# A change to a kernel

A Trainium2 kernel in raw Bass. Each change is traced through the code before it is run; then its result is given, and at the end why.

## The inputs

The reference program's inputs, by name, type and shape:

~~~text
x: float32 [1, 256, 256]
ctx_1024: float32 [1, 4096, 256]
mask_BxS2_bf1: bool [1, 4096]
L0_xattn_ln_x_g: float32 [256]
L0_xattn_ln_x_b: float32 [256]
L0_xattn_ln_l_g: float32 [256]
L0_xattn_ln_l_b: float32 [256]
L0_xattn_qn_g: float32 [64]
L0_xattn_kn_g: float32 [64]
L0_xattn_Wq: float32 [256, 1024]
L0_xattn_Wkv: float32 [256, 2048]
L0_xattn_Wout: float32 [1024, 256]
L0_xattn_bout: float32 [256]
L0_attn_Wq: float32 [256, 256]
L0_attn_bq: float32 [256]
L0_attn_Wk: float32 [256, 256]
L0_attn_bk: float32 [256]
L0_attn_Wv: float32 [256, 256]
L0_attn_bv: float32 [256]
L0_attn_Wo: float32 [256, 256]
L0_attn_bo: float32 [256]
L0_attn_Wfc: float32 [256, 256]
L0_attn_bfc: float32 [256]
L0_attn_proj: float32 [44, 16]
L0_ffn_Wg: float32 [256, 8]
L0_ffn_W1: float32 [8, 256, 1024]
L0_ffn_b1: float32 [8, 1024]
L0_ffn_W2: float32 [8, 1024, 256]
L0_ffn_b2: float32 [8, 256]
L0_ffn_Ws1: float32 [256, 1024]
L0_ffn_bs1: float32 [1024]
L0_ffn_Ws2: float32 [1024, 256]
L0_ffn_bs2: float32 [256]
~~~

## The kernel

This version passes the check below. Parts that the changes do not touch are left out, as marked.

~~~python
from contextlib import ExitStack
import concourse.bass as bass
from concourse import mybir
ALU = mybir.AluOpType
ACT = mybir.ActivationFunctionType
AX_X = mybir.AxisListType.X
F32 = mybir.dt.float32
F32R = mybir.dt.float32r
U32 = mybir.dt.uint32
P = 128
D = 256
KD = D // P
# ... lines 13 to 15 left out
CT = NCTX // P
NT = CT + QT
H = 16
DH = 64
INNER = H * DH
NPASS = H // 4
NU = NT // 2
STEPS = NPASS * NT
GT = 4
NG = CT // GT
LN_EPS = 1e-5
RMS_FLOOR = 1e-8
# ... lines 28 to 40 left out
class Turn:
    def __init__(self, c, per, i=None, ring=None):
        self.c, self.per, self.i, self.ring = c, per, i, ring or per
    def __add__(self, k):
        return Turn(self.c + k, self.per, self.i, self.ring)
# ... lines 46 to 49 left out
    def slot(self):
        return self.c % self.ring
    @property
    def lap(self):
        c = self.c // self.ring
        return c if self.i is None else self.i * (self.per // self.ring) + c
# ... lines 56 to 64 left out
class PerformerWeights:
    def __init__(self, hold, sem):
        self.w = {name: hold(name, [P, KD, D]) for name in ("Wq", "Wk", "Wv", "Wo", "Wfc")}
        self.columns = {name: hold(name, [P, KD]) for name in ("bq", "bk", "bo")}
        self.spread = {name: hold(name, [P, D]) for name in ("bv", "bfc")}
# ... lines 70 to 75 left out
class ExpertWeights:
    def __init__(self, keep, sem):
        self.keep = keep
        self.w1_raw, self.w2_raw = [keep("w1_raw0", [P, KD, F])], [keep("w2_raw0", [P, FT, D])]
# ... lines 80 to 83 left out
    def rest(self, stay):
        self.w1_raw.append(stay("w1_raw1", [P, KD, F]))
        self.w2_raw.append(stay("w2_raw1", [P, FT, D]))
        self.w1_first = stay("w1_first", [P, KD, 2, F], F32R)
        self.w2_first = stay("w2_first", [P, FT, 2, D], F32R)
# ... lines 89 to 92 left out
def perceiver_kernel(nc, a, out):
    with ExitStack() as outer:
        def sem(name):
            return outer.enter_context(nc.semaphore(name))
        def keep(name, shape, dt=F32):
            return outer.enter_context(nc.sbuf_tensor(name, shape, dt))
        x_res = keep("x_res", [P, QT, D])
        ident = keep("ident", [P, P])
        ones = keep("ones", [P, P])
        neg_half = keep("neg_half", [P, QT * H])
        fw = PerformerWeights(lambda name, shape, dt=F32: keep("f_" + name, shape, dt), sem)
        ew = ExpertWeights(keep, sem)
        attention(nc, sem, a, x_res, ident, ones, neg_half, fw, ew)
        with ExitStack() as scope:
            ew.rest(lambda name, shape, dt=F32: scope.enter_context(nc.sbuf_tensor(name, shape, dt)))
            performer(nc, sem, a, x_res, ident, neg_half, fw, ew)
            experts(nc, sem, a, x_res, ident, neg_half, ew)
        store_result(nc, sem, out, x_res)
def part_products(nc, out, stationary, moving, kd=KD):
    terms = [(k, s, m) for k in range(kd) for s, m in ((0, 0), (0, 1), (1, 0))]
    for n, (k, s, m) in enumerate(terms):
        last = nc.tensor.matmul(out, stationary(k, s), moving(k, m), start=n == 0, stop=n == len(terms) - 1)
    return last
def attention(nc, sem, a, x_res, ident, ones, neg_half, fw, ew):
    V_RING = 6
    P_RING = 4
    with ExitStack() as ctx:
        def ring(n, name, shape, dt=F32):
            return [ctx.enter_context(nc.sbuf_tensor(f"{name}{b}", shape, dt)) for b in range(n)]
        xn = ring(1, "xn", [P, NT, KD, 2, P], F32R)[0]
        tile_mask, mask_raw = ring(1, "tile_mask", [P, NT])[0], ring(1, "mask_raw", [P, CT], mybir.dt.uint8)[0]
        minus_bound, bound = ring(1, "minus_bound", [P, 1])[0], ring(1, "bound", [P, DH + 2])[0]
# ... lines 125 to 131 stand in the diff
        affine = ring(2, "affine", [P, KD, 2, P])
        wq_raw = ring(1, "wq_raw", [P, KD, D])[0]
        wq = ring(1, "wq", [P, KD, 2, D], F32R)[0]
        q_sq, qn = ring(1, "q_sq", [P, 2 * 4, DH])[0], ring(1, "qn", [P, QT, 2, P])[0]
        q_ss, q_rms = ring(1, "q_ss", [P, 2 * 4])[0], ring(1, "q_rms", [P, 2 * 4])[0]
# ... lines 137 to 147 stand in the diff
        heads_out = ring(1, "heads_out", [P, 2, NQ])[0]
# ... lines 149 to 159 stand in the diff
        z_first, z_second, zt_done, affine_done, xn_hi, xn_lo = (
            sem("z_first"), sem("z_second"), sem("zt_done"), sem("affine_done"), sem("xn_hi"), sem("xn_lo"))
        wq_in, wq_hi, wq_lo, col_done, mask_done, bound_done = (
            sem("wq_in"), sem("wq_hi"), sem("wq_lo"), sem("col_done"), sem("mask_done"), sem("bound_done"))
        q_done, q_sq_done, q_ss_done, q_rms_done, qn_done = (
            sem("q_done"), sem("q_sq_done"), sem("q_ss_done"), sem("q_rms_done"), sem("qn_done"))
# ... lines 166 to 173 stand in the diff
        block = ctx.enter_context(nc.Block())
# ... lines 175 to 187 stand in the diff
        def query_pair(t, stage):
            return (NU - 3 if t == 1 else (t - 1) * NU + 9) + stage
        @block.sync
# ... lines 191 to 197 stand in the diff
            def load_wout(g):
                sp.dma_start(wout[:], a["L0_xattn_Wout"][g * D:(g + 1) * D, :].rearrange("(j p) n -> p j n", p=P)).then_inc(wout_in, 16)
# ... lines 200 to 213 stand in the diff
                for name, tile in fw.columns.items():
                    sp.dma_start(tile[:], a["L0_attn_" + name].rearrange("(k p) -> p k", p=P)).then_inc(fw.bias_in, 16)
            for name, tile in fw.spread.items():
                sp.dma_start(tile[:], a["L0_attn_" + name].partition_broadcast(P)).then_inc(fw.bias_in, 16)
            sp.dma_start(ew.w1_raw[0][:], a["ffn_W1"][0].rearrange("(k p) f -> p k f", p=P)).then_inc(ew.w1_in[0], 16)
            sp.dma_start(ew.w2_raw[0][:], a["ffn_W2"][0].rearrange("(t p) n -> p t n", p=P)).then_inc(ew.w2_in[0], 16)
            sp.dma_start(ew.b1[:], a["ffn_b1"]).then_inc(ew.b1_in, 16)
            sp.wait_ge(fw.blocks_zeroed, 1)
            for h in range(H // KD):
                sp.dma_start(fw.proj_bd[DHP * h:DHP * (h + 1), h, :], a["L0_attn_proj"]).then_inc(fw.proj_in, 16)
            for g in range(1, NPASS):
                sp.wait_ge(wq_lo, g)
                load_queries(g)
                sp.wait_ge(w_lo, g)
                load_weights(g)
                if g >= 2:
                    sp.wait_ge(y_done, g - 1)
                    load_wout(g - 1)
            sp.wait_ge(y_done, NPASS - 1)
# ... lines 233 to 249 stand in the diff
                if u:
                    pe.wait_ge(affine_done, u)
                for k in range(KD):
                    for i in range(2):
                        last = nc.tensor.transpose(zt_ps(k)[:, i * P:(i + 1) * P], z[u % 2][:, i, k * P:(k + 1) * P], ident[:])
                last.then_inc(zt_done, 1)
            def project_q(t):
                if t == 0:
                    pe.wait_ge(xn_lo, 1)
                elif t == 1:
                    pe.wait_ge(affine_done, NU)
# ... lines 261 to 263 left out
                for j in range(QT):
                    last = part_products(nc, q_ps(t, j), lambda k, s: xn[:, j, k, s, :], lambda k, s: wq[:, k, s, :])
                last.then_inc(q_done, 1)
            def transpose_q(t):
                pe.wait_ge(qn_done, t + 1)
                for i in range(2):
# ... lines 270 to 285 stand in the diff
                    pe.wait_ge(exp_done, 2 * (n - 1))
                for j in range(2):
# ... lines 288 to 294 stand in the diff
            def weight_v(n):
                g, t = n // NT, n % NT
                if t == 0:
                    pe.wait_ge(qt_lo, g + 1)
                pe.wait_ge(exp_done, 2 * n + 2)
                for j in range(2):
                    for c in range(2):
                        last = nc.tensor.matmul(o_ps[g % 2][c * DH:(c + 1) * DH, j, :], v[n % V_RING][:, j, c, :],
                                                probs[n % P_RING][:, j, c, :], start=t == 0 and j == 0,
                                                stop=t == NT - 1 and j == 1, skip_group_check=True)
                last.then_inc(pv_done, 1)
            def totals(g):
                pe.wait_ge(sum_done, 2 * (g + 1) * NT)
                pe.wait_ge(kept_done, g + 1)
                for j in range(2):
                    for c in range(2):
                        last = nc.tensor.matmul(o_ps[g % 2][c * DH:(c + 1) * DH, j, :], ones[:, 0:DH], probs_sum[g % 2][:, j, c, :],
                                                start=True, stop=True)
                last.then_inc(totals_done, 1)
            def project_out(g):
                pe.wait_ge(wout_in, 16 * (g + 1))
                pe.wait_ge(out_kept, 2 * (g + 1))
                for i in range(QT):
                    for j in range(2):
                        last = nc.tensor.matmul(o_ps[g % 2][:, i, :], heads_out[:, j, i * P:(i + 1) * P], wout[:, j, :],
# ... lines 320 to 342 stand in the diff
                    if m == query_pair(t, 1):
                        transpose_q(t)
                if m + 3 < NU:
                    transpose_z(m + 3)
                for n in (e - 2, e - 1):
                    if exists(n):
# ... lines 349 to 351 left out
                for n in (e, e + 1):
                    if exists(n):
# ... lines 354 to 357 left out
        def _(act):
            act.dma_start(wq_raw[:], wq_view(a)[0]).then_inc(wq_in, 16)
            for s in range(2):
                act.dma_start(w_raw[:, :, s * D:(s + 1) * D], wkv_view(a)[0, s]).then_inc(w_in, 16)
            with nc.allow_non_contiguous_dma(reason="a vector onto partitions"):
                for n, name in enumerate(("ln_l_g", "ln_l_b", "ln_x_g", "ln_x_b")):
                    act.dma_start(gains[:, n // 2, n % 2, :], a["L0_xattn_" + name].rearrange("(k p) -> p k", p=P)).then_inc(gains_in, 16)
                for n, name in enumerate(("qn_g", "kn_g")):
                    act.dma_start(gq[:, n, :], a["L0_xattn_" + name].partition_broadcast(P)).then_inc(gq_in, 16)
                    for c in range(2):
                        act.dma_start(gq_col[c * DH:(c + 1) * DH, n:n + 1], a["L0_xattn_" + name].rearrange("(p o) -> p o", o=1)).then_inc(gq_in, 16)
            act.dma_start(mask_raw[:], a["mask_BxS2_bf1"]).then_inc(mask_in, 16)
            def center(u):
# ... lines 371 to 373 left out
                nc.scalar.activation(z[u % 2][:, 0, :], source(u)[:, 0, :], ACT.Identity,
                                     scale=rstd[u % 2][:, 0:1], bias=mean_off[u % 2][:]).then_inc(z_first, 1)
            def gain(u):
                which = 0 if u == 0 else 1
                act.wait_ge(zt_done, u + 1)
                if u >= 2:
                    act.wait_ge(xn_lo, u - 1)
                for k in range(KD):
                    last = nc.scalar.activation(affine[u % 2][:, k].rearrange("p i n -> p (i n)"), zt_ps(k), ACT.Identity,
                                                scale=gains[:, which, 0, k:k + 1], bias=gains[:, which, 1, k:k + 1])
                last.then_inc(affine_done, 1)
                act.wait_ge(affine_done, u + 1)
                nc.scalar.activation(xn[:, 2 * u:2 * u + 2, :, 0, :].rearrange("p i k n -> p k i n"), affine[u % 2][:], ACT.Copy).then_inc(xn_hi, 1)
            def queries_hi(t):
# ... lines 388 to 390 left out
                nc.scalar.activation(wq[:, :, 0, :], wq_raw[:], ACT.Copy).then_inc(wq_hi, 1)
            def square_q(t):
                act.wait_ge(q_done, t + 1)
                nc.scalar.activation(q_sq[:].rearrange("p h d -> p (h d)"), o_ps[t % 2][:].rearrange("p i q -> p (i q)"), ACT.Square,
                                     scale=DH ** -0.5).then_inc(q_sq_done, 1)
# ... lines 396 to 425 stand in the diff
                    act.wait_ge(y_done, g)
                nc.scalar.activation(heads_out[:], o_ps[g % 2][:], ACT.Copy).then_inc(kept_done, 1)
            def weights_hi(g):
                act.wait_ge(w_in, 32 * (g + 1))
                nc.scalar.activation(w_quad[g % 2][:, :, 0, :], w_raw[:], ACT.Copy).then_inc(w_hi, 1)
            act.wait_ge(gains_in, 64)
            center(0)
            weights_hi(0)
            center(1)
            gain(0)
            queries_hi(0)
# ... lines 437 to 446 stand in the diff
            keep_qt(0)
            center(3)
            act.wait_ge(bound_done, 1)
            for m in range(STEPS // 2 + 1):
                e = 2 * m
                for n in (e - 2, e - 1):
                    if exists(n):
                        weights(n)
                for t in range(1, NPASS):
                    if m == query_pair(t, 2):
                        keep_qt(t)
# ... lines 458 to 470 stand in the diff
                if m + 4 < NU:
                    center(m + 4)
                for t in range(1, NPASS):
                    if m == query_pair(t, -3):
                        queries_hi(t)
                    if m == query_pair(t, 0):
                        square_q(t)
                if m % NU == NU - 6 and m // NU < NPASS - 1:
                    weights_hi(m // NU + 1)
            keep_sums(NPASS - 1)
        @block.vector
        def _(dve):
# ... lines 483 to 486 left out
                dve.wait_ge(own, count[0])
            def statistics(u):
                b = u % 2
                if u == 0:
# ... lines 491 to 497 stand in the diff
                dve.wait_ge(stats_done, u + 1)
                if u >= 2:
                    dve.wait_ge(z_first, u - 1)
                    dve.wait_ge(z_second, u - 1)
# ... lines 502 to 504 left out
            def offset(u):
                b = u % 2
                dve.wait_ge(root_done, u + 1)
                if u >= 2:
                    dve.wait_ge(z_first, u - 1)
                nc.vector.scalar_tensor_tensor(mean_off[b][:], mean_var[b][:, 0, 0:1], -1.0, rstd[b][:, 0:1], ALU.mult, ALU.mult).then_inc(off_done, 1)
            def center(u):
# ... lines 512 to 514 left out
                nc.vector.tensor_scalar(z[b][:, 1, :], source(u)[:, 1, :], mean_var[b][:, 1, 0:1], rstd[b][:, 1:2],
                                        ALU.subtract, ALU.mult).then_inc(z_second, 1)
            def rest(u):
                dve.wait_ge(xn_hi, u + 1)
                tiles = xn[:, 2 * u:2 * u + 2].rearrange("p i k s n -> p k i s n")
                nc.vector.tensor_tensor(tiles[:, :, :, 1, :], affine[u % 2][:], tiles[:, :, :, 0, :].bitcast(F32), ALU.subtract).then_inc(xn_lo, 1)
            def mean_square_q(t):
                dve.wait_ge(q_sq_done, t + 1)
                nc.vector.reduce_sum(q_ss[:], q_sq[:], AX_X).then_inc(q_ss_done, 1)
            def scale_q(t):
                dve.wait_ge(q_rms_done, t + 1)
                nc.vector.scalar_tensor_tensor(qn[:].rearrange("p j i (c d) -> p (j i c) d", d=DH),
                                               q_rms[:].unsqueeze(2).to_broadcast([P, 2 * 4, DH]), 1.0 / RMS_FLOOR,
                                               o_ps[t % 2][:].rearrange("p j (h d) -> p (j h) d", d=DH), ALU.min, ALU.mult).then_inc(qn_done, 1)
            def qt_rest(t):
# ... lines 530 to 543 stand in the diff
                if n:
                    dve.wait_ge(sum_done, 2 * n + c - 1)
                seen, total = tile_mask[:, t:t + 1], probs_sum[g % 2][:, :, c, :]
                if t == 0:
                    if g >= 2:
                        dve.wait_ge(totals_done, g - 1)
# ... lines 550 to 563 stand in the diff
                    dve.wait_ge(out_kept, 2 * g)
                nc.vector.reciprocal(inverse[:, j, :], o_ps[g % 2][:, j, :]).then_inc(inverse_done, 1)
                dve.wait_ge(inverse_done, 2 * g + j + 1)
                nc.vector.tensor_tensor(heads_out[:, j, :], heads_out[:, j, :], inverse[:, j, :], ALU.mult).then_inc(out_kept, 1)
            def add_out(g):
                dve.wait_ge(y_done, g + 1)
# ... lines 570 to 575 stand in the diff
            statistics(1)
            offset(1)
            center(1)
# ... lines 579 to 583 left out
            nc.vector.scalar_tensor_tensor(gqk_col[:], gq_col[:, 0:1], DH ** -0.5, gq_col[:, 1:2], ALU.mult, ALU.mult).then_inc(col_done, 1)
            link(nc.vector.scalar_tensor_tensor(gqk[:], gq[:, 0, :], DH ** -0.5, gq[:, 1, :], ALU.mult, ALU.mult))
            nc.vector.memset(tile_mask[:, 0:QT], 1.0)
            dve.wait_ge(mask_in, 16)
            nc.vector.tensor_copy(tile_mask[:, QT:NT], mask_raw[:]).then_inc(mask_done, 1)
# ... lines 589 to 601 stand in the diff
            nc.vector.tensor_scalar(minus_bound[:], bound[:, DH + 1:DH + 2], 0.0, -1.0, ALU.max, ALU.mult).then_inc(bound_done, 1)
            qt_rest(0)
            dve.wait_ge(mask_done, 1)
            for m in range(STEPS // 2 + 1):
# ... lines 606 to 611 left out
                if exists(e - 2):
                    add_weights(e - 2, 0)
                if m + 2 < NU:
                    rest(m + 2)
# ... lines 616 to 638 stand in the diff
                if m == 2:
                    dve.wait_ge(bout_in, 16)
                    dve.wait_ge(z_first, 1)
                    dve.wait_ge(z_second, 1)
                    nc.vector.tensor_tensor(x_res[:], x_res[:], bout[:].unsqueeze(1).to_broadcast([P, QT, D]), ALU.add).then_inc(bout_added, 1)
# ... lines 644 to 649 left out
            for j in range(2):
                normalise(NPASS - 1, j)
            add_out(NPASS - 1)
# ... lines 653 to 663 stand in the diff
                                        ALU.subtract).then_inc(w_lo, 1)
            def root_of(u):
                pool.wait_ge(aggr_done, u + 1)
                if u == 0:
                    nc.gpsimd.tensor_scalar(var_eps[u % 2][:], mean_var[u % 2][:, :, 1], 1.0 + LN_EPS, LN_EPS ** 2, ALU.mult, ALU.add).then_inc(eps_done, 1)
# ... lines 669 to 671 left out
                if u >= 2:
                    pool.wait_ge(z_first, u - 1)
                    pool.wait_ge(z_second, u - 1)
                nc.gpsimd.tensor_tensor(rstd[u % 2][:], var_eps[u % 2][:], neg_half[:, 0:2], ALU.pow).then_inc(root_done, 1)
            def queries_lo(t):
                pool.wait_ge(wq_hi, t + 1)
                nc.gpsimd.tensor_tensor(wq[:, :, 1, :], wq_raw[:], wq[:, :, 0, :].bitcast(F32), ALU.subtract).then_inc(wq_lo, 1)
            def root_q(t):
                pool.wait_ge(q_ss_done, t + 1)
                nc.gpsimd.tensor_tensor(q_rms[:], q_ss[:], neg_half[:, 0:8], ALU.pow).then_inc(q_rms_done, 1)
            nc.gpsimd.memset(neg_half[:], -0.5).then_inc(const_done, 1)
            nc.gpsimd.memset(ident[:], 0.0).then_inc(ident_zeroed, 1)
            pool.wait_ge(ident_zeroed, 1)
            nc.gpsimd.affine_select(out=ident[:], in_=ident[:], compare_op=ALU.not_equal, fill=1.0,
# ... lines 686 to 688 left out
            root_of(1)
            weights_lo(0)
            queries_lo(0)
# ... lines 692 to 711 stand in the diff
                    if m == query_pair(t, 0):
                        root_q(t)
                if m % NU == NU - 5 and m // NU < NPASS - 1:
                    weights_lo(m // NU + 1)
# ... lines 716 to 723 left out
def row_norm(nc, dve, own, eps_done, root_done, src, dst, stats, mean_var, var_eps, rstd):
    for j in range(QT):
        last = nc.vector.bn_stats(stats[:, j, :], src[:, j, :])
# ... lines 727 to 729 left out
        last = nc.vector.bn_aggr(mean_var[:, j, :], stats[:, j, :])
# ... lines 731 to 734 left out
    for j in range(QT):
        last = nc.vector.tensor_scalar(dst[:, j, :], src[:, j, :], mean_var[:, j, 0:1], rstd[:, j:j + 1],
                                       ALU.subtract, ALU.mult)
    return last
def performer(nc, sem, a, x_res, ident, neg_half, fw, ew):
    HH = H // KD
    with ExitStack() as ctx:
        def sb(name, shape, dt=F32):
            return ctx.enter_context(nc.sbuf_tensor("f_" + name, shape, dt))
        w, columns, spread = fw.w, fw.columns, fw.spread
        stats, mean_var, var_eps, rstd = sb("stats", [P, QT, 6]), sb("mean_var", [P, QT, 2]), sb("var_eps", [P, QT]), sb("rstd", [P, QT])
        z, zt = sb("z", [P, QT, D]), sb("zt", [P, KD, NQ])
# ... lines 747 to 759 left out
        y = sb("y", [P, QT, D])
        ps = ctx.enter_context(nc.psum_tensor("f_ps", [P, 8, 512], F32))
        own, eps_done, root_done, z_done, zt_done, zt_kept = (
            sem("f_own"), sem("f_eps_done"), sem("f_root_done"), sem("f_z_done"), sem("f_zt_done"), sem("f_zt_kept"))
        qk_done, v_done, qk_kept, qk_lo, v_kept, proj_scaled = (
            sem("f_qk_done"), sem("f_v_done"), sem("f_qk_kept"), sem("f_qk_lo"), sem("f_v_kept"), sem("f_proj_scaled"))
        exponents_done, key_top, key_top_all = sem("f_exponents_done"), sem("f_key_top"), sem("f_key_top_all")
        less_done, exp_done, feats_done = sem("f_less_done"), sem("f_exp_done"), sem("f_feats_done")
# ... lines 768 to 771 left out
        block = ctx.enter_context(nc.Block())
        @block.sync
        def _(sp):
            sp.dma_start(ew.w1_raw[1][:], a["ffn_W1"][1].rearrange("(k p) f -> p k f", p=P)).then_inc(ew.w1_in[1], 16)
            sp.dma_start(ew.w2_raw[1][:], a["ffn_W2"][1].rearrange("(t p) n -> p t n", p=P)).then_inc(ew.w2_in[1], 16)
        @block.gpsimd
        def _(pool):
            pool.wait_ge(eps_done, 1)
            nc.gpsimd.tensor_tensor(rstd[:], var_eps[:], neg_half[:, 0:QT], ALU.pow).then_inc(root_done, 1)
# ... lines 781 to 783 left out
            nc.gpsimd.tensor_tensor(ew.w1_first[:, :, 1, :], ew.w1_raw[0][:], ew.w1_first[:, :, 0, :].bitcast(F32),
                                    ALU.subtract).then_inc(ew.w1_lo, 1)
        @block.tensor
        def _(pe):
# ... lines 788 to 805 left out
            last.then_inc(v_done, 1)
# ... lines 807 to 809 left out
            pe.wait_ge(v_kept, 1)
# ... lines 811 to 860 left out
        def _(act):
            act.wait_ge(ew.w1_in[0], 16)
            nc.scalar.activation(ew.w1_first[:, :, 0, :], ew.w1_raw[0][:], ACT.Copy).then_inc(ew.w1_hi, 1)
            act.wait_ge(ew.w2_in[0], 16)
            nc.scalar.activation(ew.w2_first[:, :, 0, :], ew.w2_raw[0][:], ACT.Copy).then_inc(ew.w2_hi, 1)
            act.wait_ge(fw.bias_in, 16 * 5)
            for n, name in enumerate(("bq", "bk")):
                for half in range(KD):
                    act.wait_ge(qk_done, n * KD + half + 1)
                    nc.scalar.activation(qk_t[:, n, half, 0, :], ps[:, 4 + 2 * n + half, 0:NQ], ACT.Identity,
                                         bias=columns[name][:, half:half + 1])
                    nc.scalar.activation(qk_sq[:, n, half, :], ps[:, 4 + 2 * n + half, 0:NQ], ACT.Square,
                                         bias=columns[name][:, half:half + 1]).then_inc(qk_kept, 1)
            for n in range(2):
                side = feats[:, n].rearrange("p j m -> p (j m)")
                act.wait_ge(less_done, n + 1)
                nc.scalar.activation(side, side, ACT.Exp).then_inc(exp_done, 1)
            act.wait_ge(qp_done, 1)
            nc.scalar.activation(qp_t[:], ps[0:PAIR, 0:4].rearrange("p b n -> p (b n)"), ACT.Copy).then_inc(qp_kept, 1)
            act.wait_ge(ht_done, 1)
            for half in range(KD):
                last = nc.scalar.activation(h_t[:, half, :], ps[:, 2 + half, 0:NQ], ACT.Identity,
                                            bias=columns["bo"][:, half:half + 1])
            last.then_inc(ht_kept, 1)
        @block.vector
        def _(dve):
            row_norm(nc, dve, own, eps_done, root_done, x_res, z, stats, mean_var, var_eps, rstd).then_inc(z_done, 1)
# ... lines 888 to 898 left out
            nc.vector.tensor_tensor(proj_p[:, 1, :], flat, proj_p[:, 0, :].bitcast(F32), ALU.subtract).then_inc(proj_scaled, 1)
            link(nc.vector.memset(v_one[:], 1.0))
            dve.wait_ge(fw.bias_in, 16 * 5)
            def lo_parts(n, name):
                for half in range(KD):
                    dve.wait_ge(qk_kept, n * KD + half + 1)
                    nc.vector.scalar_tensor_tensor(qk_t[:, n, half, 1, :], ps[:, 4 + 2 * n + half, 0:NQ], columns[name][:, half:half + 1],
                                                   qk_t[:, n, half, 0, :].bitcast(F32), ALU.add, ALU.subtract).then_inc(qk_lo, 1)
            lo_parts(0, "bq")
            dve.wait_ge(v_done, 1)
# ... lines 909 to 911 left out
            last.then_inc(v_kept, 1)
# ... lines 913 to 918 left out
            def subtract(n, most):
                link(nc.vector.tensor_tensor(less[:, n], ps[:, 4 * n:4 * n + 4, HH * M:HH * M + HH], most, ALU.add))
                nc.vector.tensor_tensor(feats[:, n].rearrange("p j (k h m) -> p (j k) h m", k=KD, m=M), exponents(n),
                                        less[:, n].unsqueeze(3).to_broadcast([P, QT * KD, HH, M]), ALU.subtract).then_inc(less_done, 1)
            def finish(n):
                dve.wait_ge(exp_done, n + 1)
                nc.vector.tensor_scalar(feats[:, n], feats[:, n], FEAT_EPS, M ** -0.5, ALU.add, ALU.mult).then_inc(feats_done, 1)
# ... lines 926 to 937 left out
            nc.vector.tensor_tensor(ew.w2_first[:, :, 1, :], ew.w2_raw[0][:], ew.w2_first[:, :, 0, :].bitcast(F32),
                                    ALU.subtract).then_inc(ew.w2_lo, 1)
            dve.wait_ge(fw.blocks_done, 2)
            dve.wait_ge(context_done, 1)
            nc.vector.tensor_tensor(kv_ctx[:], ps[0:PAIR, 4, 0:NPAIR * 2 * VW].rearrange("p (g n) -> p g n", g=NPAIR),
                                    pair_mask[:].rearrange("p c n -> p (c n)").unsqueeze(1).to_broadcast([PAIR, NPAIR, 2 * VW]),
                                    ALU.mult).then_inc(context_kept, 1)
# ... lines 945 to 957 left out
def experts(nc, sem, a, x_res, ident, neg_half, ew):
# ... lines 959 to 962 left out
    with ExitStack() as ctx:
        def sb(name, shape, dt=F32):
            return ctx.enter_context(nc.sbuf_tensor("e_" + name, shape, dt))
# ... lines 966 to 1004 left out
        def _(sp):
            sp.dma_start(wg[:], a["L0_ffn_Wg"].rearrange("(k p) e -> p k e", p=P)).then_inc(wg_in, 16)
            sp.dma_start(b2[:], a["ffn_b2"]).then_inc(b2_in, 16)
            def load(t):
                e = bass.ds(t.n, 1)
                sp.wait_ge(w1_lo, t.n - 1)
                sp.dma_start(w1_raw[t.slot][:], a["ffn_W1"][e].rearrange("e (k p) f -> p (e k) f", p=P)).then_inc(w1_in[t.slot], 16)
                sp.wait_ge(w2_lo, t.n - 1)
                sp.dma_start(w2_raw[t.slot][:], a["ffn_W2"][e].rearrange("e (t p) n -> p (e t) n", p=P)).then_inc(w2_in[t.slot], 16)
            run(sp, load, 2, E1, 2)
        @block.gpsimd
        def _(pool):
            nc.gpsimd.iota(number[:], [[1, E]], base=0, channel_multiplier=0).then_inc(numbered, 1)
            pool.wait_ge(eps_done, 1)
            nc.gpsimd.tensor_tensor(rstd[:], var_eps[:], neg_half[:, 0:QT], ALU.pow).then_inc(root_done, 1)
            def lo1(t):
                pool.wait_ge(w1_hi, t.n + 1)
                nc.gpsimd.tensor_tensor(w1[t.slot][:, :, 1, :], w1_raw[t.slot][:], w1[t.slot][:, :, 0, :].bitcast(F32),
                                        ALU.subtract).then_inc(w1_lo, 1)
# ... lines 1024 to 1031 left out
        def _(pe):
# ... lines 1033 to 1054 left out
            def down(t):
# ... lines 1056 to 1059 left out
                for half in range(2):
                    pe.wait_ge(act_lo, t.n * 2 + (1 + half))
# ... lines 1062 to 1086 left out
        def _(act):
            def hi1(t):
# ... lines 1089 to 1091 left out
                nc.scalar.activation(w1[t.slot][:, :, 0, :], w1_raw[t.slot][:], ACT.Copy).then_inc(w1_hi, 1)
            def hi2(t):
# ... lines 1094 to 1096 left out
                nc.scalar.activation(w2[t.slot][:, :, 0, :], w2_raw[t.slot][:], ACT.Copy).then_inc(w2_hi, 1)
# ... lines 1098 to 1112 left out
            nc.scalar.activation(zp[:, :, 0, :], zt[:], ACT.Copy).then_inc(zp_hi, 1)
            act.wait_ge(neg_done, 1)
            for j in range(QT):
                last = nc.scalar.activation(gate_exp[:, j, :], gate_ps[:, j * E:(j + 1) * E], ACT.Exp,
                                            bias=neg_top[:, j:j + 1], accum_out=gate_sum[:, j:j + 1])
# ... lines 1118 to 1123 left out
        def _(dve):
            row_norm(nc, dve, own, eps_done, root_done, x_res, z, stats, mean_var, var_eps, rstd).then_inc(z_done, 1)
# ... lines 1126 to 1130 left out
            def lo2(t):
                dve.wait_ge(w2_hi, t.n + 1)
                nc.vector.tensor_tensor(w2[t.slot][:, :, 1, :], w2_raw[t.slot][:], w2[t.slot][:, :, 0, :].bitcast(F32), ALU.subtract).then_inc(w2_lo, 1)
            def split_act(t):
                for half in range(2):
                    tiles = slice(half * FH, (half + 1) * FH)
                    dve.wait_ge(silu_done, t.n * BANKS + (half + 1) * (BANKS // 2))
                    if t.c >= 1:
                        dve.wait_ge(down_done, t.n * 2 + (half - 1))
                    nc.vector.tensor_copy(act_p[:, 0, tiles], act_f[:, tiles]).then_inc(act_hi, 1)
                    dve.wait_ge(act_hi, t.n * 2 + (1 + half))
                    nc.vector.tensor_tensor(act_p[:, 1, tiles], act_f[:, tiles], act_p[:, 0, tiles].bitcast(F32), ALU.subtract).then_inc(act_lo, 1)
# ... lines 1143 to 1158 left out
            nc.vector.tensor_tensor(zp[:, :, 1, :], zt[:], zp[:, :, 0, :].bitcast(F32), ALU.subtract).then_inc(zp_done, 1)
# ... lines 1160 to 1193 left out
def store_result(nc, sem, out, x_res):
    with ExitStack() as ctx:
# ... lines 1196 to 1198 left out
        def _(sp):
            sp.dma_start(out.rearrange("o (j p) d -> p (o j) d", p=P), x_res[:]).then_inc(stored, 16)
            sp.wait_ge(stored, 16)
# ... lines 1202 to 1223 left out
~~~

## The check

Each version is built for the chip and then run in the instruction-level simulator with its race detector on. The run must end, and the outputs must be finite and agree with the reference within bounds. A version can fail by a data race, a semaphore race, a deadlock, NaN or inf, wrong values, a read of memory that it has not written, or a refusal by the build. The simulator fills memory that was never written with NaN and refuses most reads of bytes that still belong to an earlier tile.

## Change 1, to the kernel above

~~~diff
--- before.py
+++ after.py
@@ -125,7 +125,7 @@
         gains = ring(1, "gains", [P, 2, 2, KD])[0]
         gq, gqk = ring(1, "gq", [P, 2, DH])[0], ring(1, "gqk", [P, DH])[0]
         gq_col, gqk_col = ring(1, "gq_col", [P, 2])[0], ring(1, "gqk_col", [P, 1])[0]
-        rows = ring(3, "rows", [P, GT, D])
+        rows = ring(2, "rows", [P, GT, D])
         stats, mean_var = ring(2, "stats", [P, 2, 6]), ring(2, "mean_var", [P, 2, 2])
         var_eps, rstd, mean_off = ring(2, "var_eps", [P, 2]), ring(2, "rstd", [P, 2]), ring(2, "mean_off", [P, 1])
         z = ring(2, "z", [P, 2, D])
@@ -137,11 +137,11 @@
         q_parts = ring(2, "q_parts", [P, 2, 2, NQ], F32R)
         w_raw = ring(1, "w_raw", [P, KD, 2 * D])[0]
         w_quad = ring(2, "w_quad", [P, KD, 2, 2 * D], F32R)
-        k_sq = ring(2, "k_sq", [P, 2, 2, DH])
-        k_ss = ring(2, "k_ss", [P, 2, 2])
-        k_rms = ring(2, "k_rms", [P, 2, 2])
-        kn = ring(2, "kn", [P, 2, 2, DH])
-        kt = ring(2, "kt", [P, 2, 2 * P], F32R)
+        k_sq = ring(2, "k_sq", [P, 2, 2 * P])
+        k_ss = ring(2, "k_ss", [P, 2, 4])
+        k_rms = ring(2, "k_rms", [P, 2, 4])
+        head_rows = ring(1, "head_rows", [P, 2])[0]
+        kt = ring(2, "kt", [P, 2, 2, 2 * P], F32R)
         v = ring(V_RING, "v", [P, 2, 2, DH])
         probs = ring(P_RING, "probs", [P, 2, 2, NQ])
         probs_sum = ring(2, "probs_sum", [P, 2, 2, NQ])
@@ -149,11 +149,11 @@
         inverse = ring(1, "inverse", [P, 2, NQ])[0]
         wout = ring(1, "wout", [P, 2, D])[0]
         bout = ring(1, "bout", [P, D])[0]
-        kv_ps = [ctx.enter_context(nc.psum_tensor(f"kv_ps{b}", [P, 2, D], F32)) for b in range(2)]
+        k_ps, v_ps = [ctx.enter_context(nc.psum_tensor(name, [P, 2, D], F32)) for name in ("k_ps", "v_ps")]
         s_ps = [[ctx.enter_context(nc.psum_tensor(f"s_ps{h}{c}", [P, 2, NQ], F32)) for c in range(2)] for h in range(2)]
         o_ps = [ctx.enter_context(nc.psum_tensor(f"o_ps{b}", [P, 2, NQ], F32)) for b in range(2)]
         x_in, gains_in, gq_in, mask_in = sem("x_in"), sem("gains_in"), sem("gq_in"), sem("mask_in")
-        rows_in = [sem(f"rows_in{b}") for b in range(3)]
+        rows_in = [sem(f"rows_in{b}") for b in range(2)]
         ident_zeroed, const_done, ident_done, own = sem("ident_zeroed"), sem("const_done"), sem("ident_done"), sem("a_own")
         stats_done, aggr_done, eps_done, root_done, off_done = (
             sem("stats_done"), sem("aggr_done"), sem("eps_done"), sem("root_done"), sem("off_done"))
@@ -166,8 +166,9 @@
         qt_done, qt_hi, qt_lo = sem("qt_done"), sem("qt_hi"), sem("qt_lo")
         w_in, w_hi, w_lo = sem("w_in"), sem("w_hi"), sem("w_lo")
         wout_in, bout_in, bout_added = sem("wout_in"), sem("bout_in"), sem("bout_added")
-        kv_done, sq_done, ss_done, rms_done = sem("kv_done"), sem("sq_done"), sem("ss_done"), sem("rms_done")
-        v_kept, kn_done, kt_done, kt_hi, kt_lo = sem("v_kept"), sem("kn_done"), sem("kt_done"), sem("kt_hi"), sem("kt_lo")
+        k_done, v_done, sq_done, ss_done, ss_kept, rms_done = (
+            sem("k_done"), sem("v_done"), sem("sq_done"), sem("ss_done"), sem("ss_kept"), sem("rms_done"))
+        v_kept, kt_hi, kt_lo, halves_done = sem("v_kept"), sem("kt_hi"), sem("kt_lo"), sem("halves_done")
         s_done, exp_done, sum_done, pv_done = sem("s_done"), sem("exp_done"), sem("sum_done"), sem("pv_done")
         kept_done, totals_done, inverse_done, out_kept, y_done, y_added = (
             sem("kept_done"), sem("totals_done"), sem("inverse_done"), sem("out_kept"), sem("y_done"), sem("y_added"))
@@ -175,13 +176,13 @@
         def exists(n):
             return 0 <= n < STEPS
         def source(u):
-            return x_res[:] if u == 0 else rows[(u + 1) // 2 % 3][:, (u + 1) % 2 * 2:(u + 1) % 2 * 2 + 2, :]
+            return x_res[:] if u == 0 else rows[(u + 1) // 2 % 2][:, (u + 1) % 2 * 2:(u + 1) % 2 * 2 + 2, :]
         def zt_ps(k):
             return o_ps[1][:, k, :]
         def q_ps(t, i):
             return o_ps[t % 2][:, i, :]
-        def kt_ps(n):
-            return s_ps[0][n % 2][:].rearrange("p i q -> p (i q)")[:, 0:2 * P]
+        def ss_ps(i):
+            return s_ps[0][0][:, 0, 4 * i:4 * i + 4]
         def ended(m):
             g = (m + 1) // NU - 1
             return g if 0 <= g < NPASS and (g + 1) * NU - 1 == m else None
@@ -191,7 +192,7 @@
         def _(sp):
             ctx_rows = a["ctx_1024"].rearrange("o (g j p) d -> g p (o j) d", p=P, j=GT)
             def load_rows(g):
-                sp.dma_start(rows[g % 3][:], ctx_rows[g - 1]).then_inc(rows_in[g % 3], 16)
+                sp.dma_start(rows[g % 2][:], ctx_rows[g - 1]).then_inc(rows_in[g % 2], 16)
             def load_weights(g):
                 for s in range(2):
                     sp.dma_start(w_raw[:, :, s * D:(s + 1) * D], wkv_view(a)[g, s]).then_inc(w_in, 16)
@@ -200,14 +201,14 @@
             def load_queries(t):
                 sp.dma_start(wq_raw[:], wq_view(a)[t]).then_inc(wq_in, 16)
             sp.dma_start(x_res[:], a["x"].rearrange("o (j p) d -> p (o j) d", p=P)).then_inc(x_in, 16)
-            for g in range(1, 4):
+            for g in range(1, 3):
                 load_rows(g)
             sp.dma_start(bout[:], a["L0_xattn_bout"].partition_broadcast(P)).then_inc(bout_in, 16)
-            for g in range(4, NG + 1):
-                sp.wait_ge(z_first, 2 * (g - 3) + 1)
-                sp.wait_ge(z_second, 2 * (g - 3) + 1)
+            load_wout(0)
+            for g in range(3, NG + 1):
+                sp.wait_ge(z_first, 2 * (g - 2) + 1)
+                sp.wait_ge(z_second, 2 * (g - 2) + 1)
                 load_rows(g)
-            load_wout(0)
             for name, tile in fw.w.items():
                 sp.dma_start(tile[:], a["L0_attn_" + name].rearrange("(k p) n -> p k n", p=P)).then_inc(fw.w_in, 16)
             with nc.allow_non_contiguous_dma(reason="a vector onto partitions"):
@@ -233,17 +234,25 @@
             load_wout(NPASS - 1)
         @block.tensor
         def _(pe):
-            def project(n):
-                g, t, b = n // NT, n % NT, n % 2
-                if t == 0:
+            def project(m):
+                g, u = m // NU, m % NU
+                if u == 0:
                     pe.wait_ge(w_lo, g + 1)
                 if g == 0:
-                    pe.wait_ge(xn_lo, t // 2 + 1)
-                if n >= 2:
-                    pe.wait_ge(kn_done, n - 1)
-                    pe.wait_ge(v_kept, n - 1)
-                part_products(nc, kv_ps[b][:].rearrange("p s n -> p (s n)"), lambda k, s: xn[:, t, k, s, :],
-                              lambda k, s: w_quad[g % 2][:, k, s, :]).then_inc(kv_done, 1)
+                    pe.wait_ge(xn_lo, u + 1)
+                if m:
+                    pe.wait_ge(kt_lo, m)
+                    pe.wait_ge(sq_done, m)
+                for j in range(2):
+                    last = part_products(nc, k_ps[:, j, :], lambda k, s: w_quad[g % 2][:, k, s, j * P:(j + 1) * P],
+                                         lambda k, s: xn[:, 2 * u:2 * u + 2, k, s, :])
+                last.then_inc(k_done, 1)
+                if m:
+                    pe.wait_ge(v_kept, 2 * m)
+                for i in range(2):
+                    last = part_products(nc, v_ps[:, i, :], lambda k, s: xn[:, 2 * u + i, k, s, :],
+                                         lambda k, s: w_quad[g % 2][:, k, s, D:2 * D])
+                last.then_inc(v_done, 1)
             def transpose_z(u):
                 pe.wait_ge(z_first, u + 1)
                 pe.wait_ge(z_second, u + 1)
@@ -270,16 +279,19 @@
                     for j in range(QT):
                         last = nc.tensor.transpose(q_ps(t, i)[:, j * P:(j + 1) * P], qn[:, j, i, :], ident[:])
                 last.then_inc(qt_done, 1)
-            def transpose_k(n):
-                pe.wait_ge(kn_done, n + 1)
-                if n >= 2:
-                    pe.wait_ge(exp_done, 2 * (n - n % 2 - 2) + 1 + n % 2)
-                for j in range(2):
-                    last = nc.tensor.transpose(kt_ps(n)[:, j * P:(j + 1) * P], kn[n % 2][:, j].rearrange("p c d -> p (c d)"), ident[:])
-                last.then_inc(kt_done, 1)
+            def sum_squares(m):
+                pe.wait_ge(sq_done, m + 1)
+                if m:
+                    pe.wait_ge(exp_done, 4 * m - 3)
+                for i in range(2):
+                    for j in range(2):
+                        last = nc.tensor.matmul(ss_ps(i)[:, 2 * j:2 * j + 2], k_sq[m % 2][:, j, i * P:(i + 1) * P], head_rows[:],
+                                                start=True, stop=True)
+                last.then_inc(ss_done, 1)
             def scores(n):
                 g, b = n // NT, n % 2
-                pe.wait_ge(kt_lo, n - n % 2 + 2)
+                pe.wait_ge(kt_lo, n // 2 + 1)
+                pe.wait_ge(ss_kept, n // 2 + 1)
                 if n % NT == 0:
                     pe.wait_ge(qt_lo, g + 1)
                 if n >= 2:
@@ -288,7 +300,7 @@
                     for t, (s, m) in enumerate(((0, 0), (0, 1), (1, 0))):
                         for c in range(2):
                             half = slice(c * DH, (c + 1) * DH)
-                            last = nc.tensor.matmul(s_ps[b][c][:, j, :], kt[b][half, s, j * P:(j + 1) * P],
+                            last = nc.tensor.matmul(s_ps[b][c][:, j, :], kt[n // 2 % 2][half, s, j, b * P:(b + 1) * P],
                                                     q_parts[g % 2][half, j, m, :], start=t == 0, stop=t == 2)
                             if j == 1 and t == 2:
                                 last.then_inc(s_done, 1)
@@ -320,23 +332,21 @@
                                                 start=j == 0, stop=j == 1)
                 last.then_inc(y_done, 1)
             pe.wait_ge(ident_done, 1)
+            pe.wait_ge(halves_done, 4)
             transpose_z(0)
             transpose_z(1)
             project_q(0)
             project(0)
-            project(1)
             transpose_z(2)
             transpose_q(0)
             for m in range(STEPS // 2 + 1):
                 e = 2 * m
-                for n in (e + 2, e + 3):
-                    if exists(n):
-                        project(n)
+                if exists(e + 2):
+                    project(m + 1)
                 if ended(m - 6) is not None:
                     project_out(ended(m - 6))
-                for n in (e, e + 1):
-                    if exists(n):
-                        transpose_k(n)
+                if exists(e):
+                    sum_squares(m)
                 for t in range(1, NPASS):
                     if m == query_pair(t, 0):
                         project_q(t)
@@ -396,30 +406,34 @@
             def keep_qt(t):
                 act.wait_ge(qt_done, t + 1)
                 nc.scalar.activation(q_parts[t % 2][:, :, 0, :], o_ps[t % 2][:], ACT.Copy, scale=gqk_col[:]).then_inc(qt_hi, 1)
-            def square(n):
-                act.wait_ge(kv_done, n + 1)
-                if n >= 2:
-                    act.wait_ge(ss_done, n - 1)
-                nc.scalar.activation(k_sq[n % 2][:].rearrange("p j c d -> p (j c d)"), kv_ps[n % 2][:, 0, :], ACT.Square,
-                                     scale=DH ** -0.5).then_inc(sq_done, 1)
+            def keep_kt(m):
+                act.wait_ge(k_done, m + 1)
+                if m >= 2:
+                    act.wait_ge(s_done, 4 * (m - 1))
+                nc.scalar.activation(kt[m % 2][:, 0], k_ps[:], ACT.Copy).then_inc(kt_hi, 1)
+            def square(m):
+                act.wait_ge(k_done, m + 1)
+                if m >= 2:
+                    act.wait_ge(ss_done, m - 1)
+                nc.scalar.activation(k_sq[m % 2][:], k_ps[:], ACT.Square, scale=DH ** -0.5).then_inc(sq_done, 1)
             def keep_v(n):
+                act.wait_ge(v_done, n // 2 + 1)
                 if n >= V_RING:
                     act.wait_ge(pv_done, n - V_RING + 1)
                 t = n % NT
-                nc.scalar.activation(v[n % V_RING][:].rearrange("p j c d -> p (j c d)"), kv_ps[n % 2][:, 1, :],
+                nc.scalar.activation(v[n % V_RING][:].rearrange("p j c d -> p (j c d)"), v_ps[:, n % 2, :],
                                      ACT.Copy, scale=tile_mask[:, t:t + 1]).then_inc(v_kept, 1)
-            def keep_kt(n):
-                act.wait_ge(kt_done, n + 1)
-                if n >= 2:
-                    act.wait_ge(s_done, 2 * (n - 1))
-                nc.scalar.activation(kt[n % 2][:, 0, :], kt_ps(n), ACT.Copy).then_inc(kt_hi, 1)
             def weights(n):
                 if n >= P_RING:
                     act.wait_ge(pv_done, n - P_RING + 1)
                     act.wait_ge(sum_done, 2 * (n - P_RING + 1))
+                act.wait_ge(rms_done, n + 1)
                 for c in range(2):
                     act.wait_ge(s_done, 2 * n + 1 + c)
-                    nc.scalar.activation(probs[n % P_RING][:, :, c, :], s_ps[n % 2][c][:], ACT.Exp, bias=minus_bound[:]).then_inc(exp_done, 1)
+                    for j in range(2):
+                        last = nc.scalar.activation(probs[n % P_RING][:, j, c, :], s_ps[n % 2][c][:, j, :], ACT.Exp,
+                                                    scale=k_rms[n // 2 % 2][:, n % 2, 2 * j + c:2 * j + c + 1], bias=minus_bound[:])
+                    last.then_inc(exp_done, 1)
             def keep_sums(g):
                 act.wait_ge(pv_done, (g + 1) * NT)
                 if g:
@@ -437,10 +451,10 @@
             gain(1)
             center(2)
             square_q(0)
+            keep_kt(0)
             square(0)
             act.wait_ge(mask_done, 1)
             keep_v(0)
-            square(1)
             keep_v(1)
             gain(2)
             act.wait_ge(col_done, 1)
@@ -458,13 +472,9 @@
                 if ended(m - 2) is not None:
                     keep_sums(ended(m - 2))
                 if exists(e + 2):
-                    square(e + 2)
-                for n in (e, e + 1):
-                    if exists(n):
-                        keep_kt(n)
-                if exists(e + 2):
+                    keep_kt(m + 1)
+                    square(m + 1)
                     keep_v(e + 2)
-                    square(e + 3)
                     keep_v(e + 3)
                 if m + 3 < NU:
                     gain(m + 3)
@@ -491,7 +501,7 @@
                     dve.wait_ge(x_in, 16)
                 else:
                     g = (u + 1) // 2
-                    dve.wait_ge(rows_in[g % 3], 16 * ((g - 1) // 3 + 1))
+                    dve.wait_ge(rows_in[g % 2], 16 * ((g - 1) // 2 + 1))
                 for i in range(2):
                     last = nc.vector.bn_stats(stats[b][:, i, :], source(u)[:, i, :])
                 last.then_inc(stats_done, 1)
@@ -530,14 +540,6 @@
                 dve.wait_ge(qt_hi, t + 1)
                 nc.vector.scalar_tensor_tensor(q_parts[t % 2][:, :, 1, :], o_ps[t % 2][:], gqk_col[:], q_parts[t % 2][:, :, 0, :].bitcast(F32),
                                                ALU.mult, ALU.subtract).then_inc(qt_lo, 1)
-            def scale_k(n):
-                dve.wait_ge(rms_done, n + 1)
-                dve.wait_ge(v_kept, n + 1)
-                if n >= 2:
-                    dve.wait_ge(kt_done, n - 1)
-                nc.vector.scalar_tensor_tensor(kn[n % 2][:], k_rms[n % 2][:].unsqueeze(3).to_broadcast([P, 2, 2, DH]), 1.0 / RMS_FLOOR,
-                                               kv_ps[n % 2][:, 0, :].rearrange("p (j c d) -> p j c d", j=2, d=DH),
-                                               ALU.min, ALU.mult).then_inc(kn_done, 1)
             def add_weights(n, c):
                 g, t = n // NT, n % NT
                 dve.wait_ge(exp_done, 2 * n + 1 + c)
@@ -550,14 +552,14 @@
                     nc.vector.tensor_scalar(total, probs[n % P_RING][:, :, c, :], seen, None, ALU.mult).then_inc(sum_done, 1)
                 else:
                     nc.vector.scalar_tensor_tensor(total, probs[n % P_RING][:, :, c, :], seen, total, ALU.mult, ALU.add).then_inc(sum_done, 1)
-            def mean_square(n):
-                dve.wait_ge(sq_done, n + 1)
-                if n >= 2:
-                    dve.wait_ge(rms_done, n - 1)
-                nc.vector.reduce_sum(k_ss[n % 2][:], k_sq[n % 2][:], AX_X).then_inc(ss_done, 1)
-            def kt_rest(n):
-                dve.wait_ge(kt_hi, n + 1)
-                nc.vector.tensor_tensor(kt[n % 2][:, 1, :], kt_ps(n), kt[n % 2][:, 0, :].bitcast(F32), ALU.subtract).then_inc(kt_lo, 1)
+            def keep_squares(m):
+                dve.wait_ge(ss_done, m + 1)
+                if m >= 2:
+                    dve.wait_ge(rms_done, 2 * (m - 1))
+                nc.vector.tensor_scalar_max(k_ss[m % 2][:].rearrange("p i h -> p (i h)"), s_ps[0][0][:, 0, 0:8], RMS_FLOOR ** 2).then_inc(ss_kept, 1)
+            def kt_rest(m):
+                dve.wait_ge(kt_hi, m + 1)
+                nc.vector.tensor_tensor(kt[m % 2][:, 1], k_ps[:], kt[m % 2][:, 0].bitcast(F32), ALU.subtract).then_inc(kt_lo, 1)
             def normalise(g, j):
                 dve.wait_ge(totals_done, g + 1)
                 if g:
@@ -570,6 +572,9 @@
                 if g:
                     dve.wait_ge(y_added, g)
                 nc.vector.tensor_tensor(x_res[:], x_res[:], o_ps[g % 2][:], ALU.add).then_inc(y_added, 1)
+            for half in range(2):
+                for c in range(2):
+                    nc.vector.memset(head_rows[half * DH:(half + 1) * DH, c:c + 1], float(half == c)).then_inc(halves_done, 1)
             statistics(0)
             offset(0)
             center(0)
@@ -589,13 +594,10 @@
             rest(1)
             mean_square_q(0)
             statistics(3)
-            mean_square(0)
+            kt_rest(0)
             scale_q(0)
-            mean_square(1)
             link(nc.vector.scalar_tensor_tensor(bound[:, 0:DH], gqk[:], -1.0, gqk[:], ALU.mult, ALU.max))
-            scale_k(0)
             link(nc.vector.reduce_max(bound[:, DH:DH + 1], bound[:, 0:DH], AX_X))
-            scale_k(1)
             link(nc.vector.tensor_scalar(bound[:, DH + 1:DH + 2], bound[:, DH:DH + 1], float(DH), -EXP_ROOM, ALU.mult, ALU.add))
             offset(3)
             center(3)
@@ -616,23 +618,16 @@
                 if exists(e - 2):
                     add_weights(e - 2, 1)
                     add_weights(e - 1, 0)
+                if exists(e):
+                    keep_squares(m)
                 if exists(e + 2):
-                    mean_square(e + 2)
-                for n in (e, e + 1):
-                    if exists(n):
-                        kt_rest(n)
+                    kt_rest(m + 1)
+                if exists(e - 2):
+                    add_weights(e - 1, 1)
                 if m + 4 < NU:
                     statistics(m + 4)
-                if exists(e - 2):
-                    add_weights(e - 1, 1)
-                if exists(e + 2):
-                    scale_k(e + 2)
-                    mean_square(e + 3)
-                if m + 4 < NU:
                     offset(m + 4)
                     center(m + 4)
-                if exists(e + 2):
-                    scale_k(e + 3)
                 for t in range(1, NPASS):
                     if m == query_pair(t, 0):
                         mean_square_q(t)
@@ -653,11 +648,11 @@
         @block.gpsimd
         def _(pool):
             def root(n):
-                pool.wait_ge(ss_done, n + 1)
-                if n >= 2:
-                    pool.wait_ge(kn_done, n - 1)
-                nc.gpsimd.tensor_tensor(k_rms[n % 2][:].rearrange("p i c -> p (i c)"), k_ss[n % 2][:].rearrange("p i c -> p (i c)"),
-                                        neg_half[:, 0:4], ALU.pow).then_inc(rms_done, 1)
+                m, i = n // 2, n % 2
+                pool.wait_ge(ss_kept, m + 1)
+                if m >= 2:
+                    pool.wait_ge(exp_done, 4 * (m - 2) + 2 * i + 2)
+                nc.gpsimd.tensor_tensor(k_rms[m % 2][:, i, :], k_ss[m % 2][:, i, :], neg_half[:, 0:4], ALU.pow).then_inc(rms_done, 1)
             def weights_lo(g):
                 pool.wait_ge(w_hi, g + 1)
                 nc.gpsimd.tensor_tensor(w_quad[g % 2][:, :, 1, :], w_raw[:], w_quad[g % 2][:, :, 0, :].bitcast(F32),
@@ -692,20 +687,17 @@
             root_of(2)
             nc.gpsimd.memset(ones[:], 1.0).then_inc(const_done, 1)
             root_q(0)
-            root(0)
-            root(1)
             root_of(3)
             nc.gpsimd.memset(fw.proj_bd[:], 0.0).then_inc(fw.blocks_zeroed, 1)
             nc.gpsimd.memset(fw.diag_bd[:], 0.5 * DHP ** -0.5).then_inc(fw.blocks_started, 1)
             nc.gpsimd.memset(fw.pair_mask[:], 1.0).then_inc(fw.blocks_started, 1)
             for m in range(STEPS // 2):
                 e = 2 * m
-                if exists(e + 2):
-                    root(e + 2)
+                if exists(e):
+                    root(e)
+                    root(e + 1)
                 if m + 4 < NU:
                     root_of(m + 4)
-                if exists(e + 2):
-                    root(e + 3)
                 for t in range(1, NPASS):
                     if m == query_pair(t, -2):
                         queries_lo(t)
~~~

### Trace

1. The hunks in diff order.
- `rows` goes from 3 slots to 2.
- `k_sq`, `k_ss`, `k_rms` and `kt` are reshaped, `kn` goes, and `head_rows` [P, 2] comes.
- `kv_ps` (2 banks) becomes `k_ps` and `v_ps`, one bank each (2·256·4 = 2048 bytes).
- `rows_in` gets two semaphores. `k_done`, `v_done`, `ss_kept` and `halves_done` are new; `kv_done`, `kn_done` and `kt_done` go.
- `source` and `load_rows` use modulus 2. `load_wout(0)` moves earlier.
- PE: `project(m)` handles a pair of tiles, `sum_squares` replaces `transpose_k`, and `scores` reads a new layout.
- ACT: `keep_kt(m)`, `square(m)` and `keep_v` change, and `weights` scales by `k_rms`.
- DVE: `keep_squares` and `kt_rest(m)` come, `scale_k` goes, and `head_rows` gets memsets. Pool: `root` moves into the same trip as the scores.

2. Rows ring. `load_rows(3)` waits `z_first` and `z_second` >= 3. Slot 1 held g=1, meaning u=1 and u=2, and a count of 3 covers u=0..2. In general the old group g-2 ends at u=2g-4, count 2g-3 = 2(g-2)+1. The DVE wait `16 * ((g - 1) // 2 + 1)` gives 16 for g=1,2 and 32 for g=3,4, each on its own semaphore. This closes.

3. Is the arithmetic preserved? `k_ps[:, j, :]` holds channels j·128.. on partitions and 256 tokens along the free dimension. `head_rows` has ones for partitions 0-63 in column 0 and 64-127 in column 1, so `sum_squares` puts head c of pair j at column 4i+2j+c, token on partition. `square` scales by DH^-0.5, giving a mean. The maximum with `RMS_FLOOR ** 2`, then power -0.5, equals the old minimum with 1/RMS_FLOOR. `weights` uses `2 * j + c`, and the score output has the key token on its partition, so a [P, 1] scale is right. Values agree.

4. `head_rows`: four DVE memsets, each with `halves_done`, and PE waits for 4. Starts 0 and 64 are quadrant starts. The moving operand `xn[:, 2 * u:2 * u + 2, k, s, :]` is [P, 2, 128] against an output [P, 256]. Both have 256 elements; whether the builder wants equal ranks is not printed, so no fault rests on it.

5. Bank `s_ps[0][0]`. `sum_squares(m)` waits `exp_done >= 4m-3`. The exp of n=2m-2, c=0 is increment 2(2m-2)+1 = 4m-3, so the last read of that bank has ended. For m=1 this is 1. DVE reads after `ss_done`; `scores(2m)` waits `ss_kept >= m+1`. Each small matmul is its own group with start and stop, so clearing bits in the bank harms no open sum. Closed.

6. `kt` and `k_sq` reuse. `keep_kt(2)` waits `s_done >= 4`: n=0 and n=1 give two each, and those are PE's readers of slot 0. `square(2)` waits `ss_done >= 1`, the reader of `k_sq[0]`. `k_ss`: `rms_done >= 2(m-1)` covers both roots of m-2. `k_rms`: at m=2, i=0, `exp_done >= 2` covers n=0; i=1 needs 4, which covers n=1. All fit.

7. PSUM writes against reads. `project(m)` waits `kt_lo >= m` and `sq_done >= m`, so both readers of `k_ps` for m-1 have finished, and `v_kept >= 2m` covers both halves of `v_ps`. Only ACT reads `v_ps`.

8. Do the two readers of `k_ps` stay apart from each other? ACT issues `nc.scalar.activation(kt[m % 2][:, 0], k_ps[:], ACT.Copy).then_inc(kt_hi, 1)` and directly behind it `nc.scalar.activation(k_sq[m % 2][:], k_ps[:], ACT.Square, ...)`. DVE runs `kt_rest(m)`, which waits only `kt_hi >= m+1` and reads `k_ps[:]`. At m=0, `kt_hi` reaches 1 when the copy completes. That releases DVE, while ACT goes on to `square(0)`, whose only wait, `k_done >= 1`, is already met. Both read the whole of one bank on all four quadrants.

9. Could another DVE wait order them? Before `kt_rest(0)` stand `mean_square_q(0)` and `statistics(3)`; neither needs `sq_done` 1, which `square(0)` raises. In the loop, `keep_squares(m)` waits `ss_done >= m+1`, which implies `sq_done >= m+1`, that is `square(m)`; the following `kt_rest(m + 1)` competes with `square(m+1)`, needing count m+2. At m=5: `sq_done` 6 is implied and 7 would be needed. In the other direction, `square(m)` waits `ss_done >= m-1` and never `kt_lo`. Nothing orders the pair on any trip, the last included.

10. Does it matter that both only read? The Trainium skill's PSUM page states that ScalarE and VectorE in the same bank and quadrant at once raise PSUM_COLLISION, reads against reads included, with wrong data. The removed `scale_k` had `dve.wait_ge(v_kept, n + 1)`, although `keep_v` only read the other half of that `kv_ps` bank; that wait kept the two readers apart and went with the block. The performer likewise puts `qk_kept` on the Square, the second ACT read, before DVE reads the bank. The new code signals on the first of its two reads.

11. Deadlock. PE trip m does `project(m+1)`, needing `kt_lo` m+1 and `v_kept` 2m+2, from the previous trip of DVE and ACT. `sum_squares(m)` needs ACT's `weights(2m-2)`, which needs `rms_done` 2m-1 from Pool trip m-1, fed by DVE's `keep_squares(m-1)`. `keep_kt(m+1)` needs `s_done` 4m, from PE trip m-1. Pool's `root(e)` needs `ss_kept` m+1 from the same trip, which depends on PE's `sum_squares(m)` only. DVE's `offset(m+4)` needs `root_of(m+4)`, behind roots whose `exp_done` 4m-4 is a past trip. Trip 0 runs from the prologue. No cycle appears.

12. Weighing. Layout, rings, counts and cross-trip order close. What stays is `square(m)` on ACT against `kt_rest(m)` on DVE over `k_ps`, unordered from m=0. The remaining doubt is whether the detector counts two reads as a bank conflict. The forecast is a race report at the first pair.

Verdict before the run: it fails with a data race (chance of passing: 17 in 100).

### Result

The version failed with a data race.

~~~text
PsumBankConflict: PSUM bank conflict (core 0): DVE READ(k_ps) and the earlier Activation READ(k_ps) both use PSUM bank 0, partitions 0-31, and nothing orders them: the earlier instruction is Activation instruction #28 and engine DVE is only synchronized with Activation instructions through #27.
Prior Instruction I-5394 : ACT Activation wait:S[k_done]>=1 out=[dt.float32@k_sq0_set:[[512, 128], [1, 512]]] in=[dt.float32@k_ps_set:[[512, 128], [1, 512]], 0, 0.125, 0] func=ActivationFunctionType.Square  update:S[sq_done]++1
Current Instruction I-7647 : DVE TensorTensor wait:S[kt_hi]>=1 out=[dt.float32r@kt0_set+512:[[1024, 128], [1, 512]]] in=[dt.float32@k_ps_set:[[512, 128], [1, 512]], dt.float32@kt0_set:[[1024, 128], [1, 512]]] op=AluOpType.subtract  update:S[kt_lo]++1
  Fi
~~~

## Trying a fix

Steps 8 to 10 found it. The "earlier" line is ACT's Square, instruction #28, waiting `k_done` >= 1; #27 is the Copy that raises `kt_hi`, all that the DVE subtract awaits. `kt_rest` needs `sq_done` too; waiting there covers the prologue and every trip. The message's tail is cut.

~~~diff
--- before.py
+++ after.py
@@ -560,4 +560,5 @@
             def kt_rest(m):
                 dve.wait_ge(kt_hi, m + 1)
+                dve.wait_ge(sq_done, m + 1)
                 nc.vector.tensor_tensor(kt[m % 2][:, 1], k_ps[:], kt[m % 2][:, 0].bitcast(F32), ALU.subtract).then_inc(kt_lo, 1)
             def normalise(g, j):
~~~

`square(m)` raises `sq_done` to m+1, so DVE reads `k_ps` only after both ACT reads; ACT's next reads follow `project(m + 1)`, which waits `kt_lo` >= m+1. The new wait closes no cycle: `square(m + 1)` needs `k_done` m+2 and `ss_done` m, neither dependent on `kt_rest(m + 1)`. Later `sq_done` increments follow the counted ones on ACT. The risk is a second fault hidden behind the first pair, perhaps in left-out lines; the printed counts close. Chance of passing: 85 in 100.

The patched version passed the check.

The run confirms that waiting `sq_done` in `kt_rest` removes the conflict and that no second fault shows; the patched version was not run on a chip. It cures the fault. It gives up only the overlap of the Square with DVE's subtract, which was the fault itself. The `kt_hi` wait in `kt_rest` is now implied. Raising `kt_hi` from the second of ACT's two reads would be another place to mend.

## Why change 1 failed

The Trainium skill's PSUM page gives the rule that decides the case: two engines may not use one bank and quadrant at once, reads included. `k_ps` is exactly one bank. Before the change, `scale_k` waited `rms_done` and `v_kept`, which kept the DVE read behind both of ACT's reads of `kv_ps`.

On a chip an overlap would matter: the page reports error 1004 and mostly wrong data for colliding readers. The overlap on this kernel is not run on a chip.

The trace in hindsight. Steps 8 to 10 decided it: the unordered pair, the missing second wait, and the rule for reads with the lost `v_kept` wait. One word of step 11 is false: `root(e)`'s count does not depend on `sum_squares(m)` only. From m=2 `keep_squares(m)` also waits `rms_done >= 2(m-1)`, and from m=1 it stands in DVE's order behind `add_weights(e - 1, 0)`, which needs `exp_done` 4m-1. ACT raises that count in `weights(2m-1)`, whose `rms_done` 2m comes from the Pool trip before, so no cycle follows and the conclusion stands. The result settles the doubt of step 12: the detector does count two reads as a conflict. The pass of the patched version, which keeps the head-row matmuls, the ring of two and the same-trip roots, agrees in the simulator with steps 2 to 6 and with the conclusion of step 11, and answers the operand shape question left open in step 4.

To carry over. When a change gives one PSUM bank two reading engines on the same quadrant, check that the semaphore releasing the second engine comes after the first engine's last read there, as `sq_done` does in the repair, or that each later read by the first engine waits for the second engine's read, since read against read also collides.
